# A change to a kernel

A Trainium2 kernel in Tile. Each change is traced through the code before it is run; then its result is given, and at the end why.

## The inputs

The reference program's inputs, by name, type and shape:

~~~text
L0_attn_X: float32 [1, 1024, 256]
L0_attn_ln_w: float32 [256]
L0_attn_ln_b: float32 [256]
L0_attn_W_in: float32 [256, 768]
L0_attn_W_out: float32 [256, 256]
L0_ffn_Wg: float32 [8, 256, 256]
L0_ffn_Wu: float32 [8, 256, 256]
L0_ffn_Wd: float32 [8, 256, 256]
L0_ffn_Ga: float32 [2, 256, 64]
L0_ffn_Gb: float32 [2, 64, 256]
L0_ffn_Ua: float32 [2, 256, 64]
L0_ffn_Ub: float32 [2, 64, 256]
L0_ffn_Da: float32 [2, 256, 64]
L0_ffn_Db: float32 [2, 64, 256]
L0_ffn_Wr: float32 [256, 8]
L0_ffn_temperature: float32 [1]
L1_attn_Wq: float32 [256, 2048]
L1_attn_Wk: float32 [256, 2048]
L1_attn_Wv: float32 [256, 2048]
L1_attn_Wb: float32 [256, 16]
L1_attn_bb: float32 [16]
L1_attn_Wg: float32 [256, 2048]
L1_attn_Wo: float32 [2048, 256]
L1_attn_qconv_w: float32 [2048, 4]
L1_attn_qconv_b: float32 [2048]
L1_attn_kconv_w: float32 [2048, 4]
L1_attn_kconv_b: float32 [2048]
L1_attn_qn_w: float32 [128]
L1_attn_qn_b: float32 [128]
L1_attn_kn_w: float32 [128]
L1_attn_kn_b: float32 [128]
L1_ffn_gate_weight: float32 [16, 256]
L1_ffn_gate_up_weights: float32 [16, 352, 256]
L1_ffn_down_weights: float32 [16, 256, 176]
L1_ffn_shared_gate_up: float32 [704, 256]
L1_ffn_shared_down: float32 [256, 352]
~~~

## The kernel

This version passes the check below. Parts that the changes do not touch are left out, as marked.

~~~python
import math
from contextlib import ExitStack
import concourse.bass as bass
import concourse.tile as tile
from concourse import mybir
from concourse.masks import make_identity
from concourse._compat import with_exitstack
F32, I32, U32 = mybir.dt.float32, mybir.dt.int32, mybir.dt.uint32
AF = mybir.ActivationFunctionType
ALU = mybir.AluOpType
AX = mybir.AxisListType
PSUM = bass.MemoryType.PSUM
P = 128
T = 1024
TT = T // P
HALF = 512
D = 256
KC = D // P
EPS = 1e-5
H = 16
DH = 16
SLOT = 32
ROT = DH // 2
DK = 128
HG = 2
E0, F0, R0, NL = 8, 256, 64, 2
E1, F1, TOP1 = 16, 176, 4
FS = 2 * F1
SP1 = 14
CP, CT = 112, 3
CAP = CP * CT
SLOTS = SP1 * T
SPARE = 16 * T
FD = FS + (E1 - SP1) * F1
FG1 = 4
UNITS = ((0, 2), (2, 2), (4, 4))
L1F = [(lo, min(FG1 * P, FD - lo)) for lo in range(0, FD, FG1 * P)]
FT = F1 - P
UP = 64
GW = 2 * P + UP + FT
SW = KC * GW + 2 * D
S3 = 3
XW, XID, XR = D, D + SP1, D + 16
G_CENTER = 1.0 / math.e
G_LOWER = 0.5 - math.log(4.0 / 3.0)
G_UPPER = 0.5
C_LNW, C_LNB, C_QCW, C_KCW, C_QCB, C_KCB, C_QNW, C_QNB, C_KNW, C_KNB, C_ALL = (
    0, 2, 4, 68, 132, 148, 164, 165, 166, 167, 168,
)
class Net:
    def __init__(self, ctx, tc, a, out):
        self.tc, self.nc, self.a, self.out = tc, tc.nc, a, out
        nc = self.nc
        self.const = ctx.enter_context(tc.tile_pool(name="const", bufs=1))
        self.keep = ctx.enter_context(tc.tile_pool(name="keep", bufs=1))
        self.wpool = ctx.enter_context(tc.tile_pool(name="wts", bufs=2))
        self.small = ctx.enter_context(tc.tile_pool(name="small", bufs=4))
        self.row = ctx.enter_context(tc.tile_pool(name="row", bufs=3))
        self.dram = ctx.enter_context(tc.tile_pool(name="dram", bufs=1, space=bass.MemoryType.DRAM))
        self.x = self.keep.tile([P, TT, D], F32, name="x")
        self.acc = self.keep.tile([P, TT, D], F32, name="acc")
        self.hT = self.keep.tile([P, KC, T], F32, name="hT")
        xin = a["x"].rearrange("(t p) d -> p t d", p=P)
        def load_x(i):
            nc.sync.dma_start(out=self.x[:, 2 * i : 2 * i + 2, :], in_=xin[:, 2 * i : 2 * i + 2, :])
        self.load_x = load_x
        self.cp = self.const.tile([P, C_ALL], F32, name="cp")
# ... lines 68 to 70 left out
        self.ident = self.const.tile([P, P], F32, name="ident")
        make_identity(nc, self.ident)
        self.nhalf = self.const.tile([P, TT], F32, name="nhalf")
        nc.gpsimd.memset(self.nhalf, -0.5)
        self.mv0 = self.const.tile([P, TT, 2], F32, name="mv0")
        self.mvs = self.const.tile([P, 3, TT, 2], F32, name="mvs")
        self.rss = self.const.tile([P, 3, TT], F32, name="rss")
        self.norms = [0] * (TT // 2)
        self.rs0 = self.const.tile([P, TT], F32, name="rs0")
# ... lines 80 to 84 left out
        with tc.tile_pool(name="late", reuse_waits="tile", bufs=1) as late:
            self.w_out = late.tile([P, KC, D], F32, name="w_out")
            self.oT = late.tile([P, H * SLOT // P, T], F32, name="oT")
            with tc.tile_pool(name="awts", reuse_waits="tile", bufs=1) as aw:
                self.w_in = aw.tile([P, KC, 3 * D], F32, name="w_in")
                self.rope = aw.tile([P, TT, 3, ROT], F32, name="rope")
                nc.sync.dma_start(out=self.w_in, in_=a["w_in"].rearrange("(k p) f -> p k f", p=P))
                nc.sync.dma_start(out=self.rope, in_=a["rope"].rearrange("(t p) j c -> p t j c", p=P))
                self.low = aw.tile([NL * R0, 6, D], F32, name="low")
                self.attention0()
            self.experts0()
        with tc.tile_pool(name="route", reuse_waits="tile", bufs=1) as self.route:
# ... lines 97 to 106 left out
        for _ in range(2):
# ... lines 108 to 112 left out
    def load_next(self, after=None):
# ... lines 114 to 117 left out
        w = self.wpool.tile([P, 3 * FG1 * D], F32, tag="w", name=f"w_{kind}_{g}")
        def put(at, n, *shape):
            v = w[:, at : at + n]
            if len(shape) == 2:
                return v.rearrange("p (a b) -> p a b", a=shape[0])
            return v.rearrange("p (a b c) -> p a b c", a=shape[0], b=shape[1])
# ... lines 124 to 162 left out
    def scales(self, srcs):
        nc = self.nc
        n = len(srcs)
        mv = self.small.tile([P, n, 2], F32, tag="mv", name="mv")
        for i, src in enumerate(srcs):
            st = self.small.tile([P, 6], F32, tag="st", name="st")
            nc.vector.bn_stats(st, src)
            nc.vector.bn_aggr(mv[:, i, :], st)
        ve, rs, nb = (self.small.tile([P, n], F32, tag=t, name=t) for t in ("ve", "rs", "nb"))
# ... lines 172 to 175 left out
    def pair(self, v, tp):
        return [v[:, 2 * tp + i, :] for i in range(2)]
    def pinned(self, ins):
        return self.tc.keep_in_program_order(ins)
    def turning(self, ps, tp, acc=None):
        nc, pinned = self.nc, self.pinned
        xs, accs = self.pair(self.x, tp), self.pair(self.acc, tp)
        def small(tag, *shape):
            return self.small.tile([P, 2, *shape], F32, tag=tag, name=tag)
        def stats(mv, i, src):
            st = self.small.tile([P, 6], F32, tag="st", name="st")
            pinned(nc.vector.bn_stats(st, src))
            pinned(nc.vector.bn_aggr(mv[:, i, :], st))
        def scale(mv, rs):
            ve = small("ve")
            pinned(nc.vector.tensor_scalar(ve, mv[:, :, 1], EPS, None, ALU.add))
            nc.gpsimd.tensor_tensor(rs, ve, self.nhalf[:, 0:2], ALU.pow)
        n = self.norms[tp]
# ... lines 194 to 202 left out
        yield
        mv2, rs2 = small("mv", 2), small("rs")
        for i, x in enumerate(xs):
            pinned(nc.vector.scalar_tensor_tensor(x, accs[i], rs[:, i : i + 1], x, ALU.mult, ALU.add))
            yield
            stats(mv2, i, x)
            yield
        scale(mv2, rs2)
        yield
        nb = small("nb")
        pinned(nc.vector.scalar_tensor_tensor(nb, mv2[:, :, 0], -1.0, rs2, ALU.mult, ALU.mult))
        yield
        if n == 2:
            h = self.hrow[:, 2 * tp : 2 * tp + 2, 0:D]
        else:
            h = self.row.tile([P, 2, D], F32, tag="h2", name="h")
        for i, x in enumerate(xs):
            nc.scalar.activation(
                h[:, i, :], x, AF.Identity, scale=rs2[:, i : i + 1], bias=nb[:, i : i + 1]
            )
        ps = (yield) or ps
        self.turn(ps, h, tp)
        yield
    SCALED, NORMED, PIECES = 5, 10, 12
    def turn(self, ps, h, tp):
        nc = self.nc
        pt = ps.tile([P, KC, 2, P], F32, tag="b1", name="pt")
        for i in range(2):
            for k in range(KC):
                nc.tensor.transpose(pt[:, k, i, :], h[:, i, k * P : (k + 1) * P], self.ident)
        nc.scalar.copy(
            self.hT[:, :, 2 * tp * P : (2 * tp + 2) * P], pt.rearrange("p k i t -> p k (i t)")
        )
    def turn_over(self, ps, tts):
        def take(t, n):
            for _ in range(n):
                next(t)
        t = self.turning(ps, tts[0] // 2)
        if tts[0] // 2 % 2 == 0:
            take(t, self.SCALED)
            self.first_pair = t
            return
        first = self.first_pair
        take(first, self.NORMED - self.SCALED)
        take(t, self.SCALED)
        take(first, self.PIECES - self.NORMED)
        take(t, self.PIECES - self.SCALED)
        for t in (first, t):
            self.todo.extend([None, None, lambda ps, t=t: t.send(ps)])
    def shifted(self):
        nc = self.nc
        lost = self.small.tile([P, 3, TT], F32, tag="lost", bufs=1, name="lost")
        shift = self.small.tile([P, TT], F32, tag="shift", bufs=1, name="shift")
        nc.gpsimd.tensor_tensor(lost, self.mvs[:, :, :, 0], self.rss, ALU.mult)
        nc.gpsimd.tensor_tensor(shift, lost[:, 0, :], lost[:, 1, :], ALU.add)
        nc.gpsimd.tensor_tensor(shift, shift, lost[:, 2, :], ALU.add)
        nc.gpsimd.tensor_scalar(shift, shift, -1.0, None, ALU.mult)
        for tt in range(TT):
            x = self.x[:, tt, :]
            self.pinned(nc.scalar.activation(x, x, AF.Identity, bias=shift[:, tt : tt + 1]))
    def catch_up(self, ps, n):
        while self.todo and n > 0:
            step = self.todo.pop(0)
            if step is not None:
                step(ps)
            n -= 1
    def turn_out(self, ps, tts):
        nc = self.nc
        rs, nb = self.scales([self.acc[:, tt, :] for tt in tts])
        outv = self.out.rearrange("(t p) d -> p t d", p=P)
        for i, tt in enumerate(tts):
            x, acc = self.x[:, tt, :], self.acc[:, tt, :]
            nc.scalar.activation(
                acc, acc, AF.Identity, scale=rs[:, i : i + 1], bias=nb[:, i : i + 1]
            )
            nc.vector.tensor_tensor(x, x, acc, ALU.add)
            nc.sync.dma_start(out=outv[:, tt, :], in_=x)
    def merged(self, ps):
        nc = self.nc
        views = self.loaded[0]
        for e in range(NL):
            r = slice(e * R0, (e + 1) * R0)
            for i in range(3):
                pl = ps.tile([P, KC, D], F32, tag="b1", name="pl")
# ... lines 287 to 294 left out
    def normed0(self, tts):
# ... lines 296 to 298 left out
        for i, tt in enumerate(tts):
            st = self.small.tile([P, 6], F32, tag="st", name="st")
            nc.vector.bn_stats(st, self.x[:, tt, :])
            nc.vector.bn_aggr(mv[:, i, :], st)
        ve, rsx = (self.small.tile([P, n], F32, tag=t, name=t) for t in ("ve0", "rsx0"))
# ... lines 304 to 306 left out
        for i, tt in enumerate(tts):
            xn = self.row0.tile([P, D], F32, tag="h", bufs=6, name="xn")
# ... lines 309 to 313 left out
    def normed_by_channel(self, tt, xn, ps):
        nc = self.nc
        pt = ps.tile([P, KC, P], F32, tag="b1", name="pt")
        for k in range(KC):
            nc.tensor.transpose(pt[:, k, :], xn[:, k * P : (k + 1) * P], self.ident)
        for k in range(KC):
            nc.scalar.activation(
                self.hT[:, k, tt * P : (tt + 1) * P], pt[:, k, :], AF.Identity,
                scale=self.cp[:, C_LNW + k : C_LNW + k + 1],
                bias=self.cp[:, C_LNB + k : C_LNB + k + 1],
            )
    def project0(self, tt, ps, qk, va, rotate):
        nc = self.nc
        pq = ps.tile([P, 2 * D], F32, tag="b1", name="pq")
        pv = ps.tile([P, D], F32, tag="b1", name="pv")
# ... lines 329 to 336 left out
        ra = self.row0.tile([P, 2 * H, ROT], F32, tag="ra", bufs=2, name="ra")
        rb = self.row0.tile([P, 2 * H, ROT], F32, tag="rb", bufs=2, name="rb")
# ... lines 339 to 343 left out
        if rotate is not nc.vector:
            turn = self.row0.tile([P, 2 * H, ROT], F32, tag="rc", bufs=2, name="rc")
# ... lines 346 to 352 left out
    def attention0(self):
        nc, tc = self.nc, self.tc
        G = P // SLOT
        NG = H // G
        QT = TT // 2
        with ExitStack() as ctx:
            self.row0 = ctx.enter_context(tc.tile_pool(name="a_row", reuse_waits="tile", bufs=2))
            big = ctx.enter_context(tc.tile_pool(name="a_big", reuse_waits="tile", bufs=1))
            qkp = ctx.enter_context(tc.tile_pool(name="a_qk", reuse_waits="tile", bufs=2))
            pp = ctx.enter_context(tc.tile_pool(name="a_p", reuse_waits="tile", bufs=6))
            ps = ctx.enter_context(tc.tile_pool(name="a_ps", reuse_waits="tile", bufs=7, space=PSUM))
            pso = ctx.enter_context(tc.tile_pool(name="a_pso", reuse_waits="tile", bufs=1, space=PSUM))
            qk = big.tile([P, TT, 2, H, SLOT], F32, name="qk")
            va = big.tile([P, TT, H, SLOT], F32, name="va")
            oT = self.oT
            kT = big.tile([P, NG, T], F32, name="kT")
# ... lines 369 to 373 left out
            def turned(dst, g, j, hf):
                pt = ps.tile([P, QT, P], F32, tag="b1", name="pt")
                for i in range(QT):
                    s = qk[:, hf * QT + i, j, g * G : (g + 1) * G, :].rearrange("p h c -> p (h c)")
                    nc.tensor.transpose(pt[:, i, :], s, self.ident)
                nc.scalar.copy(dst, pt.rearrange("p a b -> p (a b)"))
            def rows(j):
                return slice(j * SLOT, (j + 1) * SLOT)
            def half(hf):
                return slice(hf * HALF, (hf + 1) * HALF)
# ... lines 384 to 386 left out
            def unsigned(n):
                qh, g = steps[n]
                raws[n] = qkp.tile([P, HALF], F32, tag="qT", bufs=2, name=f"qT_{qh}_{g}")
                turned(raws[n], g, 0, qh)
            def signed(n):
                qh, g = steps[n]
                ready[qh, g] = qkp.tile([P, HALF], F32, tag="qTm", name=f"qTm_{qh}_{g}")
                turned(ready[qh, g], g, 0, qh)
            def largest(first):
# ... lines 396 to 398 left out
                for n, (qh, g) in enumerate(steps):
                    raw = raws.pop(n)
                    pm = self.small.tile([P, QT, G, 2], F32, tag="pm", bufs=2, name="pm")
                    for s, (kh, tt, pair) in enumerate(order):
                        if n == 0 and s == len(order) // 2:
                            turned(kT[:, 0, half(1)], 0, 1, 1)
                        scs = [ps.tile([P, HALF], F32, tag="b1", name="sc") for _ in range(2)]
# ... lines 406 to 435 left out
            def gather(n):
                while sums and n > 0:
                    if len(sums) > 1 and n > 1 and sums[0][0] is sums[1][0]:
                        sums.pop(0)
                        sums.pop(0)[0](slice(0, HALF))
                        n -= 2
                        continue
                    do, c = sums.pop(0)
                    if c is not None:
                        do(c)
                    n -= 1
            def attend(qh, g, alone):
                qm = ready.pop((qh, g))
                po = []
                def summed(st, pe):
                    def do(c):
                        if st == 0:
                            po.append(pso.tile([P, HALF], F32, tag="po", name="po"))
                        for j in range(G):
                            nc.tensor.matmul(
                                po[0][rows(j), c], va[:, st, g * G + j, :], pe[j // 2][:, j % 2, c],
                                start=(st == 0), stop=(st == TT - 1 and c.stop == HALF),
                            )
                        if st == TT - 1 and c.stop == HALF:
                            nc.scalar.copy(oT[:, g, half(qh)], po[0])
# ... lines 461 to 464 left out
                def score(sc, st, j):
                    nc.tensor.matmul(
                        sc, kT[rows(j), g, st * P : (st + 1) * P], qm[rows(j), :],
                        start=True, stop=True,
                    )
                scale = 1.0 / math.sqrt(DH)
                for st in range(TT):
                    pe = {}
                    pairs = list(reversed(range(G // 2)))
                    if alone():
                        scs = []
                        for pair in pairs:
                            pe[pair] = pp.tile([P, 2, HALF], F32, tag="pe", name="pe")
                            for i in range(2):
                                scs.append((pair, i, ps.tile([P, HALF], F32, tag="b1", name="sc")))
# ... lines 480 to 487 left out
                    for pair in pairs:
                        pe[pair] = pp.tile([P, 2, HALF], F32, tag="pe", name="pe")
                        for i in range(2):
                            sc = ps.tile([P, HALF], F32, tag="b1", name="sc")
# ... lines 492 to 500 left out
            def finished_slowly():
                for _ in range(6):
                    yield
                for tp in range(QT // 2):
                    cx = self.row.tile([P, 2, H, DH], F32, tag="h2", name="cx")
# ... lines 506 to 513 left out
                    def acc(i):
                        po = ps.tile([P, D], F32, tag="b1", name="po")
                        projected(2 * tp + i, cT[:, :, i, :], po)
# ... lines 517 to 519 left out
            def by_token(tt, dst, ps):
                pt = ps.tile([P, H, SLOT], F32, tag="b1", name="pt")
                for g in range(NG):
                    nc.tensor.transpose(
                        pt[:, g * G : (g + 1) * G, :].rearrange("p h c -> p (h c)"),
                        oT[:, g, tt * P : (tt + 1) * P], self.ident,
                    )
                rec = self.small.tile([P, H, 1], F32, tag="rec", name="rec")
                self.pinned(nc.vector.reciprocal(rec, pt[:, :, DH : DH + 1]))
                self.pinned(
                    nc.vector.tensor_tensor(dst, pt[:, :, 0:DH], rec.to_broadcast([P, H, DH]), ALU.mult)
                )
            def by_channel(cx, ps):
                cx = cx.rearrange("p i h c -> p i (h c)")
                pc = ps.tile([P, KC, 2, P], F32, tag="b1", name="pc")
                for i in range(2):
                    for k in range(KC):
                        nc.tensor.transpose(pc[:, k, i, :], cx[:, i, k * P : (k + 1) * P], self.ident)
                cT = self.row.tile([P, KC, 2, P], F32, tag="cT", bufs=2, name="cT")
                nc.scalar.copy(cT, pc)
                return cT
            def projected(tt, cT, po):
                for k in range(KC):
                    nc.tensor.matmul(
                        po, cT[:, k, :], self.w_out[:, k, :], start=(k == 0), stop=(k == KC - 1)
                    )
                self.pinned(
                    nc.vector.scalar_tensor_tensor(
                        self.acc[:, tt, :], self.x[:, tt, :], self.rs0[:, tt : tt + 1], po,
                        ALU.mult, ALU.add,
                    )
                )
            def finished(qh):
                tps = range(qh * QT // 2, (qh + 1) * QT // 2)
                cxs = {}
                def one(tp, i, ps):
                    if i == 0:
                        cxs[tp] = self.row.tile([P, 2, H, DH], F32, tag="h2", name="cx")
                    by_token(2 * tp + i, cxs[tp][:, i, :, :], ps)
                def two(tp, ps):
                    cxs[tp] = by_channel(cxs[tp], ps)
                def three(tp, ps):
                    cT = cxs.pop(tp)
                    po = ps.tile([P, 2, D], F32, tag="b1", name="po")
                    for i in range(2):
                        projected(2 * tp + i, cT[:, :, i, :], po[:, i, :])
                    self.turn_over(ps, [2 * tp, 2 * tp + 1])
# ... lines 567 to 579 left out
            def project(tt):
                if tt + 1 < TT:
                    self.normed_by_channel(*xns[tt + 1], ps)
                self.project0(tt, ps, qk, va, nc.vector if tt < 6 else nc.gpsimd)
# ... lines 584 to 586 left out
            def beside():
# ... lines 588 to 596 left out
                ve = self.small.tile([P, TT], F32, tag="ve1", bufs=1, name="ve1")
# ... lines 598 to 602 left out
            def pull():
                nonlocal pulled
                pulled += 1
                return next(ahead)
# ... lines 607 to 627 left out
            for _ in after:
                pass
            self.todo.extend(finished(1))
    def first_k(self, pool, sc, n, k):
        nc = self.nc
        sh = [P, TT, n]
        top = pool.tile([P, TT, 8], F32, name="top8")
        for tt in range(TT):
            nc.vector.max(top[:, tt, :], sc[:, tt, :])
        least = top[:, :, k - 1 : k].to_broadcast(sh)
        within = pool.tile(sh, F32, name="within")
        nc.gpsimd.memset(within, 1.0)
        nc.gpsimd.memset(within[:, :, 0:1], 0.0)
        gt, eq, nth = (pool.tile(sh, F32, name=s) for s in ("gt", "eq", "nth"))
        more = pool.tile([P, TT, 1], F32, name="more")
# ... lines 643 to 653 left out
    def by_token(self, pool, ps, w, n):
        nc = self.nc
        wT = pool.tile([n, T], F32, name="wT")
        for hf in range(2):
            pt = ps.tile([n, 4, P], F32, tag="b1", name="pt")
            for i in range(4):
                nc.tensor.transpose(pt[:, i, :], w[:, hf * 4 + i, :], self.ident)
            nc.scalar.copy(wT[:, hf * HALF : (hf + 1) * HALF], pt.rearrange("n a b -> n (a b)"))
        return wT
    def logits(self, ps, wr, n):
        nc = self.nc
        pl = ps.tile([P, TT, n], F32, tag="b1", name="pl")
        for tt in range(TT):
            for k in range(KC):
                nc.tensor.matmul(
                    pl[:, tt, :], self.hT[:, k, tt * P : (tt + 1) * P], wr[:, k, :],
                    start=(k == 0), stop=(k == KC - 1),
                )
        return pl
    def in_dram(self, name, w, n):
        d = self.dram.tile([n, T], F32, name=name)
        self.nc.sync.dma_start(out=d, in_=w)
        return d
    def gated(self, ps, tmp, wg, wu, mid, m, hf, part=None):
# ... lines 678 to 682 left out
        pg = ps.tile([m, n], F32, tag="b1", name="pg")
        pu = ps.tile([m, n], F32, tag="b1", name="pu")
# ... lines 685 to 687 left out
        sg = tmp.tile([m, n], F32, tag="sg", name="sg")
        nc.scalar.activation(sg, pg, AF.Silu)
        nc.vector.tensor_tensor(mid, sg, pu, ALU.mult)
    def down(self, ps, pieces, first, hf=None, then=None, more=None):
        nc = self.nc
        begin, end = (0, TT) if hf is None else (hf * TT // 2, (hf + 1) * TT // 2)
        units = [list(range(tt, tt + 2)) for tt in range(begin, end, 2)]
        for tts in units:
            po = ps.tile([P, len(tts), D], F32, tag="b1", name="po")
            for i, tt in enumerate(tts):
                at = tt - begin
                for n, (left, right) in enumerate(pieces):
                    nc.tensor.matmul(
                        po[:, i, :], left[:, at * P : (at + 1) * P], right,
                        start=(n == 0), stop=(n == len(pieces) - 1),
                    )
            dst = self.acc[:, tts[0] : tts[-1] + 1, :]
            if more is not None:
                nc.vector.tensor_tensor(dst, more[:, tts[0] : tts[-1] + 1, :], po, ALU.add)
            elif first:
                nc.scalar.copy(dst, po)
            else:
                nc.vector.tensor_tensor(dst, dst, po, ALU.add)
            if then is not None:
                then(ps, tts)
    def experts(self, ps, tmp, midp, groups, route, weigh, then):
        nc = self.nc
        def start(g, tiles, hf):
            mid = midp.tile([P, len(tiles), HALF], F32, tag="mid", name=f"mid_{g}_{hf}")
            return g, tiles, hf, mid
        def gates(half, some=slice(None)):
            g, tiles, hf, mid = half
            for i, (wg, wu, right, m, row) in list(enumerate(tiles))[some]:
                self.gated(ps, tmp, wg, wu, mid[0:m, i, :], m, hf)
                self.catch_up(ps, 2)
                if g > 1:
                    weight(half, i)
        def weight(half, i):
            g, tiles, hf, mid = half
            m, row = tiles[i][3:]
            w = weigh(row, m)
            if w is not None:
                v = mid[0:m, i, :]
                nc.vector.tensor_tensor(v, v, w[0:m, hf * HALF : (hf + 1) * HALF], ALU.mult)
        def down(*parts):
            pieces = [
                (mid[0:m, i, :], right)
                for _, tiles, _, mid in parts
                for i, (wg, wu, right, m, row) in enumerate(tiles)
            ]
            g, _, hf, _ = parts[-1]
            last = g == len(groups) - 1
            self.down(ps, pieces, g == 0, hf, then if last else None)
            if hf == 1:
                self.load_next()
        a, b = groups[0](), groups[1]()
        halves = {}
        for hf in range(2):
            for g, tiles in ((0, a), (1, b)):
                halves[g, hf] = start(g, tiles, hf)
                if (g, hf) == (1, 1):
                    gates(halves[g, hf], slice(0, -2))
                    next(route)
                    gates(halves[g, hf], slice(-2, None))
                else:
                    gates(halves[g, hf])
            self.catch_up(ps, len(self.todo))
            if hf == 0:
                next(route)
        for g in range(2):
            for hf in range(2):
# ... lines 759 to 779 left out
    def experts0(self):
        nc, tc, a = self.nc, self.tc, self.a
        with ExitStack() as ctx:
            one = ctx.enter_context(tc.tile_pool(name="b_one", reuse_waits="tile", bufs=1))
            midp = ctx.enter_context(tc.tile_pool(name="b_mid", reuse_waits="tile", bufs=4))
            tmp = ctx.enter_context(tc.tile_pool(name="b_tmp", reuse_waits="tile", bufs=3))
            wp = ctx.enter_context(tc.tile_pool(name="b_w", reuse_waits="tile", bufs=4))
            ps = ctx.enter_context(tc.tile_pool(name="b_ps", reuse_waits="tile", bufs=8, space=PSUM))
            wr = one.tile([P, KC, E0], F32, name="wr")
            nc.sync.dma_start(out=wr, in_=a["e0_wr"].rearrange("(k p) e -> p k e", p=P))
            temp = one.tile([P, 1], F32, name="temp")
            nc.sync.dma_start(out=temp, in_=a["e0_t"].partition_broadcast(P))
            spreads = {}
            def route():
                w = self.router0(one, ps, wr, temp)
                yield
                spreads["all"] = self.in_dram("w0", self.by_token(one, ps, w, E0), E0)
                yield
            def weigh(row, m):
                if row not in spreads:
                    t = wp.tile([P, T], F32, tag="w", name="w")
                    nc.sync.dma_start(out=t, in_=spreads["all"][row, :].partition_broadcast(P))
                    spreads[row] = t
                return spreads[row]
            def group(g):
                wg, wu, wd = self.loaded.pop(0)
                return [
                    (
                        lambda k, e=e, f=f: wg[:, e * KC + k, f * P : (f + 1) * P],
                        lambda k, e=e, f=f: wu[:, e * KC + k, f * P : (f + 1) * P],
                        wd[:, e * KC + f, :], P, 2 * g + e,
                    )
                    for e in range(2) for f in range(F0 // P)
                ]
            groups = [lambda g=g: group(g) for g in range(E0 // 2)]
            self.experts(ps, tmp, midp, groups, route(), weigh, self.turn_over)
    def router0(self, one, ps, wr, temp):
        nc = self.nc
        sh = [P, TT, E0]
        def new(name, shape=sh):
            return one.tile(shape, F32, name=name)
# ... lines 821 to 835 left out
        def normed(v, s):
            nc.vector.tensor_scalar(s, s, 1e-8, None, ALU.max)
            nc.vector.reciprocal(s, s)
            nc.vector.tensor_tensor(v, v, s.to_broadcast(sh), ALU.mult)
        def total(v, name):
            s = new(name, [P, TT, 1])
            nc.vector.tensor_reduce(s, v, AX.X, ALU.add)
            return s
# ... lines 844 to 848 left out
        some = new("some", [P, TT, 1])
# ... lines 850 to 855 left out
    def attention1(self):
        nc, tc, a = self.nc, self.tc, self.a
        C = P
        NC = T // C
        with ExitStack() as ctx:
            one = ctx.enter_context(tc.tile_pool(name="c_one", reuse_waits="tile", bufs=1))
            sp = ctx.enter_context(tc.tile_pool(name="c_st", reuse_waits="tile", bufs=9))
            ps = ctx.enter_context(tc.tile_pool(name="c_ps", reuse_waits="tile", bufs=4, space=PSUM))
            ps2 = ctx.enter_context(tc.tile_pool(name="c_ps2", reuse_waits="tile", bufs=2, space=PSUM))
            idr = one.tile([P, NC, C], F32, name="idr")
            nc.vector.tensor_copy(idr, self.ident.unsqueeze(1).to_broadcast([P, NC, C]))
            wb = one.tile([P, KC, H], F32, name="wb")
            nc.sync.dma_start(out=wb, in_=a["wb"].rearrange("(k p) h -> p k h", p=P))
            bb = one.tile([H, 1], F32, name="bb")
            nc.sync.dma_start(out=bb, in_=a["bb"].unsqueeze(1))
            btok = one.tile([P, NC, H], F32, name="btok")
            rows = self.dram.tile([2, H, T], F32, name="rows")
            two = ctx.enter_context(tc.tile_pool(name="c_two", reuse_waits="tile", bufs=2))
            beta, decay, begin, prod = (
                two.tile([H, NC, C], F32, tag=t, name=s)
                for t, s in (("y", "beta"), ("qg", "decay"), ("sn", "begin"), ("gate", "prod"))
            )
            def flat(v):
                return v.rearrange("h c t -> h (c t)")
            def shares(hf):
                c = slice(hf * HALF, (hf + 1) * HALF)
                pb = ps.tile([H, HALF], F32, tag="b1", name="pb")
                for k in range(KC):
                    nc.tensor.matmul(
                        pb, wb[:, k, :], self.hT[:, k, c], start=(k == 0), stop=(k == KC - 1)
                    )
                nc.scalar.activation(flat(beta)[:, c], pb, AF.Sigmoid, bias=bb)
            nc.gpsimd.memset(begin, 0.0)
            def decays(hf):
                n = slice(hf * NC // 2, (hf + 1) * NC // 2)
                pt = ps.tile([P, NC // 2, H], F32, tag="b1", name="pt")
# ... lines 892 to 904 left out
            def column(at):
                return self.cp[:, at : at + 1]
            def convolved(h, hh, w, cw, cb, nw, nb, z):
                px = ps2.tile([P, T], F32, tag="x2", name="px")
                y = two.tile([P, T], F32, tag="y", name="y")
                def taps(lo, hi):
                    nc.scalar.activation(
                        y[:, lo:hi], px[:, lo:hi], AF.Identity,
                        scale=column(cw + 4 * h + 3), bias=column(cb + h),
                    )
                    for j in range(1, 4):
                        at = max(lo, j)
                        nc.vector.scalar_tensor_tensor(
                            y[:, at:hi], px[:, at - j : hi - j], column(cw + 4 * h + 3 - j),
                            y[:, at:hi], ALU.mult, ALU.add,
                        )
# ... lines 921 to 936 left out
                st = self.small.tile([P, NC, 6], F32, tag="st8", name="st8")
                for hf in range(2):
                    pt = ps.tile([P, 4, P], F32, tag="b1", name="pt")
# ... lines 940 to 945 left out
                def new(name):
                    return self.small.tile([P, NC], F32, tag=name, name=name)
                d, mean, ve, rs, shift = (new(s) for s in ("d8", "mean8", "ve8", "rs8", "shift8"))
                nc.vector.tensor_tensor(d, st[:, :, 1], st[:, :, 4], ALU.subtract)
                nc.vector.scalar_tensor_tensor(mean, d, -0.5, st[:, :, 1], ALU.mult, ALU.add)
# ... lines 951 to 955 left out
                nc.gpsimd.tensor_tensor(rs, ve, self.nhalf, ALU.pow)
                nc.vector.scalar_tensor_tensor(shift, mean, -1.0, rs, ALU.mult, ALU.mult)
                yield
                sn = two.tile([P, NC, P], F32, tag="sn", name="sn")
                for n in range(NC):
                    nc.scalar.activation(
                        sn[:, n, :], pts[n // 4][:, n % 4, :], AF.Identity,
                        scale=rs[:, n : n + 1], bias=shift[:, n : n + 1],
                    )
                yield
                for hf in range(2):
                    pt = ps.tile([P, 4, P], F32, tag="b1", name="pt")
                    for i in range(4):
                        nc.tensor.transpose(pt[:, i, :], sn[:, hf * 4 + i, :], self.ident)
                    nc.scalar.activation(
                        z[:, hf * HALF : (hf + 1) * HALF], pt.rearrange("p a b -> p (a b)"),
                        AF.Identity, scale=column(nw), bias=column(nb),
                    )
                yield
            groups = {}
            def begin_group(g):
                wq, wk, wv, wg, wo = self.loaded.pop(0)
                og = two.tile([P, HG, T], F32, tag="og", name="og")
                vb = two.tile([P, NC, HG, DK], F32, tag="vb", name="vb")
                groups[g] = (wq, wk, wv, wg, wo, og, vb)
            def values(g):
                wv, vb = groups[g][2], groups[g][6]
                for n in range(0, NC, 2):
                    pv = ps.tile([P, 2, HG, DK], F32, tag="b1", name="pv")
# ... lines 985 to 998 left out
            def enter(h):
# ... lines 1000 to 1003 left out
                kn = two.tile([P, T], F32, tag="kn", name="kn")
                qn = two.tile([P, T], F32, tag="qn", name="qn")
                dec = two.tile([P, NC, C], F32, tag="dec", name="dec")
                spread = two.tile([P, 2, T], F32, tag="spread", name="spread")
                gate = two.tile([P, T], F32, tag="gate", name="gate")
# ... lines 1009 to 1012 left out
                def gated(hf):
                    c = slice(hf * HALF, (hf + 1) * HALF)
                    pg = ps.tile([P, HALF], F32, tag="b1", name="pg")
                    for k in range(KC):
                        nc.tensor.matmul(
                            pg, wg[:, k, hh * DK : (hh + 1) * DK], self.hT[:, k, c],
                            start=(k == 0), stop=(k == KC - 1),
                        )
                    nc.scalar.activation(gate[:, c], pg, AF.Silu)
# ... lines 1022 to 1064 left out
            def tok(n):
                return slice(n * C, (n + 1) * C)
            def attend(h):
# ... lines 1068 to 1070 left out
                qg = two.tile([P, T], F32, tag="qg", name="qg")
# ... lines 1072 to 1074 left out
                def chunks(hf):
                    return enumerate(range(hf * 4, hf * 4 + 4))
                def by_token(hf):
                    pk = ps.tile([P, 4, DK], F32, tag="b1", name="pk")
                    for i, n in chunks(hf):
                        nc.tensor.transpose(pk[:, i, :], kn[:, tok(n)], self.ident)
                    ke = kes[hf] = two.tile([P, 4, DK], F32, tag="ke", name="ke")
                    nc.vector.tensor_tensor(
                        ke, pk, dec[:, hf * 4 : hf * 4 + 4, C - 1 : C].to_broadcast([P, 4, DK]), ALU.mult
                    )
                def within(hf):
                    nonlocal state
                    psc = ps.tile([P, 4, C], F32, tag="b1", name="psc")
                    for i, n in chunks(hf):
                        nc.tensor.matmul(psc[:, i, :], kn[:, tok(n)], qn[:, tok(n)], start=True, stop=True)
                    pr = prs[hf] = two.tile([P, 4, C], F32, tag="pr", name="pr")
                    nc.vector.tensor_tensor(pr, psc, dec[:, hf * 4 : hf * 4 + 4, :], ALU.mult)
                    pkv = ps.tile([P, 4, DK], F32, tag="b1", name="pkv")
# ... lines 1093 to 1098 left out
                    for i, n in chunks(hf):
                        if n == NC - 1:
                            continue
                        new = sp.tile([P, DK], F32, tag="state", name="state")
# ... lines 1103 to 1110 left out
                def gathered(hf):
                    po = ps.tile([P, 4, C], F32, tag="b1", name="po")
# ... lines 1113 to 1125 left out
                if h == H - 1:
# ... lines 1127 to 1136 left out
                    sums = [ps2.tile([P, 2, HALF], F32, tag="x2", name="sums") for _ in range(2)]
# ... lines 1138 to 1164 left out
            for _ in enter(0):
                pass
            for h in range(H):
                ahead = enter(h + 1) if h + 1 < H else iter(())
                for _ in attend(h):
                    next(ahead, None)
                for _ in ahead:
                    pass
                if h >= 1:
                    self.empty(h - 1)
    def ways(self):
        nc = self.nc
        def new(name, *shape, dtype=F32):
            return self.route.tile([P, *shape], dtype, name=name)
# ... lines 1179 to 1182 left out
        self.slots = self.dram.tile([SLOTS, XR], F32, name="slots")
        self.sums = [self.dram.tile([T, D], F32, name=f"sums_{i}") for i in range(2)]
# ... lines 1185 to 1200 left out
        for tt in range(TT):
# ... lines 1202 to 1205 left out
    def slot_rows(self, e):
        return self.slots[e * T : e * T + CAP, :].rearrange("(i p) c -> p i c", p=CP)
    def empty(self, n):
        nc = self.nc
        if n < SP1:
            self.pinned(nc.sync.dma_start(out=self.slot_rows(n), in_=self.blank[0:CP, :, :]))
        if n < TT:
            for d in self.sums:
                self.pinned(nc.sync.dma_start(out=d[n * P : (n + 1) * P, :], in_=self.blank[:, 0, 0:D]))
    def experts1(self):
        nc, tc, a = self.nc, self.tc, self.a
        with ExitStack() as ctx:
            def pool(name, bufs, **more):
                return ctx.enter_context(tc.tile_pool(name=name, reuse_waits="tile", bufs=bufs, **more))
            one, midp, tmp, wp = pool("d_one", 1), pool("d_mid", 1), pool("d_tmp", 3), pool("d_w", 1)
            sw, xsp, tp_, sp, small = (
                pool("d_sw", 2), pool("d_xs", 3), pool("d_xt", 2), pool("d_s", 3), pool("d_small", 2)
            )
            mk = pool("d_mk", 4)
            ps = pool("d_ps", 8, space=PSUM)
            wr = one.tile([P, KC, E1], F32, name="wr")
            nc.sync.dma_start(out=wr, in_=a["e1_wrT"].rearrange("(k p) e -> p k e", p=P))
            rems = [one.tile([P, CAP], F32, name=f"rem_{i}") for i in range(3)]
# ... lines 1229 to 1231 left out
            def load(t):
                lo, n = t * S3, min(S3, SP1 - t * S3)
                w = sw.tile([P, S3, SW], F32, tag="sw", name=f"sw_{t}")
                nc.sync.dma_start(
                    out=w[:, 0:n, :], in_=a["e1_s"][lo : lo + n].rearrange("e p c -> p e c")
                )
                triples[t] = w
            def weights(e):
                w = triples[e // S3][:, e % S3, :]
                return (
                    w[:, 0 : KC * GW].rearrange("p (k f) -> p k f", k=KC),
                    w[:, KC * GW :].rearrange("p (f d) -> p f d", f=2),
                )
            def behind(ins, others):
                for name in others:
                    info = mybir.DependencyInfo(mybir.DependencyClass.Sync, mybir.DependencyReason.DATA)
                    tc.add_manual_dep(ins.ins, name, info, reason="the same rows")
            w = one.tile([P, TT, E1], F32, name="w")
            chosen = one.tile([P, TT, E1], F32, name="chosen")
            within = one.tile([P, TT, E1], F32, name="within")
            nc.gpsimd.memset(within, 1.0)
            nc.gpsimd.memset(within[:, :, 0:1], 0.0)
            place = one.tile([P, TT, TOP1], I32, name="place")
            counts = one.tile([P, len(UNITS), E1], F32, name="counts")
            def routed(u):
# ... lines 1257 to 1259 left out
                def new(name, *shape):
                    return small.tile([P, TT // 2, *shape], F32, tag=name, name=name)[:, 0:N]
                v, c = w[:, n, :], chosen[:, n, :]
                pl = ps.tile(sh, F32, tag="b1", name="pl")
# ... lines 1264 to 1300 left out
                pr = ps.tile(sh, F32, tag="b1", name="pr")
# ... lines 1302 to 1336 left out
            def crowded():
                pc = ps.tile([P, E1], F32, tag="b1", name="pc")
                for u in range(len(UNITS)):
                    nc.tensor.matmul(
                        pc, self.ones, counts[:, u, :], start=(u == 0), stop=(u == len(UNITS) - 1)
                    )
                most = one.tile([P, 1], F32, name="most")
                nc.vector.tensor_reduce(most, pc[:, 0:SP1], AX.X, ALU.max)
                over = one.tile([P, 1], I32, name="over")
                nc.vector.tensor_scalar(over, most, float(CAP), None, ALU.is_gt)
                return nc.values_load(
                    over[0:1, 0:1], min_val=0, max_val=1,
                    skip_runtime_bounds_check_because="the result of a comparison",
                )
            spread = {}
            def spreads():
                n = E1 - SP1
                wT = one.tile([n, T], F32, name="wT")
                for hf in range(2):
                    pt = ps.tile([n, 4, P], F32, tag="b1", name="pt")
# ... lines 1357 to 1360 left out
                for lo in range(FS // P * P, FD, P):
                    m = min(P, FD - lo)
                    t = wp.tile([P, T], F32, name=f"w_{lo}")
# ... lines 1364 to 1371 left out
            def group(g):
                gT, uT, dT = self.loaded.pop(0)
                begin, rows = L1F[g]
                for i in range(-(-rows // P)):
                    lo = begin + i * P
                    m = min(P, begin + rows - lo)
                    tiles.append((
                        lambda k, i=i, m=m: gT[:, k, i * P : i * P + m],
                        lambda k, i=i, m=m: uT[:, k, i * P : i * P + m],
                        dT[0:m, i, :], m, lo,
                    ))
            group(0)
            mids = [
                midp.tile([P, -(-FD // P), HALF], F32, name=f"mid_{hf}") for hf in range(2)
            ]
            def gates(i, hf, part=None):
                wg, wu, right, m, lo = tiles[i]
                self.gated(ps, tmp, wg, wu, mids[hf][0:m, i, :], m, hf, part)
# ... lines 1390 to 1403 left out
                gates(i, 0, late)
            self.catch_up(ps, len(self.todo))
            group(1)
            gates(FG1, 0)
            next(units[2])
            for i in range(FG1 + 1, len(tiles)):
                gates(i, 0)
            gates(0, 1)
            next(units[2])
            gates(1, 1)
            spreads()
            gates(2, 1)
            full = crowded()
            for i in range(3, len(tiles)):
                gates(i, 1)
            self.shifted()
            def weighted(hf):
                for i, (wg, wu, right, m, lo) in enumerate(tiles):
                    if lo in spread:
                        v = mids[hf][0:m, i, :]
                        nc.vector.tensor_tensor(
                            v, v, spread[lo][0:m, hf * HALF : (hf + 1) * HALF], ALU.mult
                        )
            def products(hf):
                return [(mids[hf][0:m, i, :], right) for i, (wg, wu, right, m, lo) in enumerate(tiles)]
            def silu_times(g, pg, pu, mid):
                nc.scalar.activation(g, pg, AF.Silu)
                nc.vector.tensor_tensor(mid, g, pu, ALU.mult)
            def gated(e, right, n, mid, rem):
                wg, _ = weights(e)
                outs = []
                for lo, m in ((0, P), (P, P), (2 * P, UP + FT)):
                    p = ps.tile([m, n], F32, tag="b1", name="pe")
# ... lines 1437 to 1441 left out
                g = sp.tile([P, 2, CAP], F32, tag="g", name="g")
# ... lines 1443 to 1445 left out
            def to_slots():
                rows, marks, turned, inner, added = {}, {}, {}, {}, {}
                def fetch(e):
                    rows[e] = xsp.tile([CP, CT, XR], F32, tag="xs", name="xs")
                    nc.sync.dma_start(out=rows[e], in_=self.slot_rows(e))
                def turn(e):
                    xT = turned[e] = tp_.tile([P, KC, CAP], F32, tag="xT", name="xT")
                    for k in range(KC):
                        pt = ps.tile([P, CAP], F32, tag="b1", name="pt")
# ... lines 1455 to 1463 left out
                    share = mk.tile([CP, CT, 1], F32, tag="share", name="share")
                    number = mk.tile([CP, CT, 1], I32, tag="number", name="number")
# ... lines 1466 to 1469 left out
                def middle(e):
                    mid = sp.tile([P, CAP], F32, tag="mid", name="mid")
                    inner[e] = mid, rems[e % 3]
                    xT = turned.pop(e)
                    gated(e, lambda k: xT[:, k, :], CAP, mid, rems[e % 3])
                def out(e):
                    share, number = marks.pop(e)
                    wd = weights(e)[1]
                    ys = sp.tile([CP, CT, D], F32, tag="ys", name="ys")
                    for lo in range(0, CT, 2):
                        n = min(2, CT - lo)
                        po = ps.tile([CP, n, D], F32, tag="b1", name="po")
                        for i in range(n):
                            c = slice((lo + i) * CP, (lo + i + 1) * CP)
                            for f in range(2):
                                nc.tensor.matmul(
                                    po[:, i, :], inner[e][f][:, c], wd[:, f, :],
                                    start=(f == 0), stop=(f == 1),
                                )
                        for i in range(n):
                            nc.scalar.activation(
                                ys[:, lo + i, :], po[:, i, :], AF.Copy,
                                scale=share[:, lo + i, :],
                            )
                    for i in range(CT):
                        sent = nc.gpsimd.indirect_dma_start(
                            out=self.sums[e % 2][:, :],
                            out_offset=bass.IndirectOffsetOnAxis(
                                ap=number[:, i, :].bitcast(U32), axis=0
                            ),
                            in_=ys[:, i, :], in_offset=None, bounds_check=T - 1,
                            oob_is_err=False, compute_op=ALU.add,
                        )
                        tc.declare_no_dep(
                            sent.ins, group=f"added_{e}", reason="an expert has a token once"
                        )
                        tc.add_to_no_dep_group(f"added_{e}", sent.ins)
                        behind(sent, added.get(e - 2, ()))
                        added.setdefault(e, []).append(sent.ins.name)
                fetch(0)
                load(0)
                fetch(1)
                fetch(2)
                load(1)
                turn(0)
                for e in range(SP1):
                    if e + 1 < SP1:
                        turn(e + 1)
                    if e + 3 < SP1:
                        fetch(e + 3)
                    middle(e)
                    if e > 0:
                        out(e - 1)
                    if e in (3, 4):
                        weighted(e - 3)
                    if e > 0 and e % S3 == 0 and (e // S3 + 1) * S3 < SP1:
                        load(e // S3 + 1)
                out(SP1 - 1)
                last = (SP1 - 1) % 2
                halves = [slice(hf * TT // 2, (hf + 1) * TT // 2) for hf in range(2)]
                pairs = [slice(tp * 2, tp * 2 + 2) for tp in range(TT // 2)]
                got = self.hT.rearrange("p k t -> p (k t)").rearrange("p (t d) -> p t d", d=D)
                other = self.hrow[:, :, 0:D]
                def fetched(dst, which, tts, e):
                    rows = slice(tts.start * P, tts.stop * P)
                    read = nc.sync.dma_start(
                        out=dst[:, tts, :],
                        in_=self.sums[which][rows, :].rearrange("(t p) d -> p t d", p=P),
                    )
                    behind(read, added[e])
                for tts in halves:
                    fetched(other, 1 - last, tts, SP1 - 2)
                for tts in pairs:
                    fetched(got, last, tts, SP1 - 1)
                def plus(dst, x, y):
                    nc.vector.tensor_tensor(dst, x, y, ALU.add)
                acc = self.acc
                self.down(ps, products(0), True, 0, None, other)
                for tts in pairs[:2]:
                    plus(acc[:, tts, :], acc[:, tts, :], got[:, tts, :])
                    self.turn_out(ps, [tts.start, tts.start + 1])
                for tts in pairs[2:]:
                    plus(other[:, tts, :], other[:, tts, :], got[:, tts, :])
                self.down(ps, products(1), True, 1, lambda ps, tts: self.turn_out(ps, tts), other)
            def to_all():
                for hf in range(2):
                    weighted(hf)
                    self.down(ps, products(hf), True, hf)
                for e in range(SP1):
                    if e % S3 == 0:
                        load(e // S3)
                    wd = weights(e)[1]
                    for q in range(TT // 2):
                        n = 2 * P
                        mid = sp.tile([P, CAP], F32, tag="mid", name="mid")
                        rem = rems[(TT // 2 * e + q) % 3]
                        gated(e, lambda k: self.hT[:, k, q * n : (q + 1) * n], n, mid[:, 0:n], rem)
                        for i in range(2):
                            tt = 2 * q + i
                            po = ps.tile([P, D], F32, tag="b1", name="po")
                            for f, left in enumerate((mid, rem)):
                                nc.tensor.matmul(
                                    po, left[:, i * P : (i + 1) * P], wd[:, f, :],
                                    start=(f == 0), stop=(f == 1),
                                )
                            acc = self.acc[:, tt, :]
                            nc.vector.scalar_tensor_tensor(
                                acc, po, self.hrow[:, tt, XW + e : XW + e + 1], acc, ALU.mult, ALU.add
                            )
                for tp in range(TT // 2):
                    self.turn_out(ps, [2 * tp, 2 * tp + 1])
# ... lines 1581 to 1585 left out
def sandwich_kernel(ctx: ExitStack, tc: tile.TileContext, a, out):
    Net(ctx, tc, a, out)
def _rope_table():
    import numpy as np
    f = np.float32
    inv = (f(1.0) / np.power(f(10000.0), np.arange(0, ROT, 2, dtype=f) / f(ROT))).astype(f)
    ang = (np.arange(T, dtype=f)[:, None] * inv[None, :]).astype(f)
    t = np.zeros((T, 3, ROT), f)
    t[:, 0, :] = np.repeat(np.cos(ang), 2, axis=-1)
    t[:, 1, : ROT // 2] = np.sin(ang)
    t[:, 2, : ROT // 2] = -np.sin(ang)
    return t
# ... lines 1598 to 1600 left out
    def swap(v):
        return v.transpose(0, 2, 1)
    def by_channel(v):
        return v.reshape(H, DK, -1).transpose(1, 0, 2).reshape(DK, -1)
# ... lines 1605 to 1617 left out
    slots = np.zeros((SP1, P, SW), f)
# ... lines 1619 to 1643 left out
def kernel(**inputs):
# ... lines 1645 to 1648 left out
    aps = {
        k: nc.dram_tensor(f"in_{k}", v.shape, mybir.dt.from_np(v.dtype), kind="ExternalInput").ap()
        for k, v in arrays.items()
    }
    out = nc.dram_tensor("out_y", (T, D), F32, kind="ExternalOutput").ap()
# ... lines 1654 to 1658 left out
~~~

## The check

Each version is built for the chip and then run in the instruction-level simulator with its race detector on. The run must end, and the outputs must be finite and agree with the reference within bounds. A version can fail by a data race, a semaphore race, a deadlock, NaN or inf, wrong values, a read of memory that it has not written, or a refusal by the build. The simulator fills memory that was never written with NaN and refuses most reads of bytes that still belong to an earlier tile. Tile gives a tile its slot at its first write; tiles of one tag take their slots in the order in which the code first writes them, while other ready work may be reordered; a deadlock over slots is found when the kernel is built. The race detector takes semaphore waits and drains, with what follows from them, as order. Queue order serves between TensorE's matmuls and transposes, except in the row-tile case below; on another engine it does not order a compute instruction's write after an earlier compute instruction's read, whatever the distance. It also counts as data races, when nothing orders them, two engines on one PSUM bank and 32-partition quadrant, reads included; two matmuls from different row tiles of one tiling mode into one bank and quadrant; and two Pool instructions in which different Q7 cores both read or both write the same 16 partitions, the cores being counted from each operand's start partition. A wait on an engine's compute instruction covers its earlier compute instructions. Most reads of SBUF or PSUM bytes last written under another tensor's name are refused, padding included.

## Change 1, to the kernel above

~~~diff
--- before.py
+++ after.py
@@ -251,15 +251,16 @@
             self.todo.extend([None, None, lambda ps, t=t: t.send(ps)])
     def shifted(self):
         nc = self.nc
-        lost = self.small.tile([P, 3, TT], F32, tag="lost", bufs=1, name="lost")
-        shift = self.small.tile([P, TT], F32, tag="shift", bufs=1, name="shift")
+        lost = self.route.tile([P, 3, TT], F32, name="lost")
+        shift = self.route.tile([P, TT], F32, name="shift")
         nc.gpsimd.tensor_tensor(lost, self.mvs[:, :, :, 0], self.rss, ALU.mult)
         nc.gpsimd.tensor_tensor(shift, lost[:, 0, :], lost[:, 1, :], ALU.add)
         nc.gpsimd.tensor_tensor(shift, shift, lost[:, 2, :], ALU.add)
         nc.gpsimd.tensor_scalar(shift, shift, -1.0, None, ALU.mult)
-        for tt in range(TT):
+        def add(tt):
             x = self.x[:, tt, :]
-            self.pinned(nc.scalar.activation(x, x, AF.Identity, bias=shift[:, tt : tt + 1]))
+            nc.scalar.activation(x, x, AF.Identity, bias=shift[:, tt : tt + 1])
+        return add
     def catch_up(self, ps, n):
         while self.todo and n > 0:
             step = self.todo.pop(0)
@@ -1416,7 +1417,7 @@
             full = crowded()
             for i in range(3, len(tiles)):
                 gates(i, 1)
-            self.shifted()
+            shift = self.shifted()
             def weighted(hf):
                 for i, (wg, wu, right, m, lo) in enumerate(tiles):
                     if lo in spread:
@@ -1522,6 +1523,8 @@
                         out(e - 1)
                     if e in (3, 4):
                         weighted(e - 3)
+                    if 0 <= e - 3 < TT:
+                        shift(e - 3)
                     if e > 0 and e % S3 == 0 and (e // S3 + 1) * S3 < SP1:
                         load(e // S3 + 1)
                 out(SP1 - 1)
@@ -1552,6 +1555,8 @@
                     plus(other[:, tts, :], other[:, tts, :], got[:, tts, :])
                 self.down(ps, products(1), True, 1, lambda ps, tts: self.turn_out(ps, tts), other)
             def to_all():
+                for tt in range(TT):
+                    shift(tt)
                 for hf in range(2):
                     weighted(hf)
                     self.down(ps, products(hf), True, hf)
~~~

### Trace

1. The hunks, in order.
- Hunk 1a: `lost` [P, 3, 8] and `shift` [P, 8], both fp32, move from pool `small` (tags "lost" and "shift", bufs=1) to `self.route` (bufs=1, `reuse_waits="tile"`), without explicit tags.
- Hunk 1b: the loop of eight ScalarE activations on `self.x[:, tt, :]` becomes the closure `add(tt)`, which `shifted` returns. The `pinned` wrapper is dropped.
- Hunk 2: `shift = self.shifted()` in `experts1` keeps the closure. The four GpSimd instructions stay at this place.
- Hunk 3: the expert loop of `to_slots` calls `shift(e - 3)` when `0 <= e - 3 < TT`.
- Hunk 4: `to_all` begins with `shift(tt)` for tt from 0 to 7.
- No PSUM tile, no DMA and no manual semaphore is touched.

2. Is `self.route` open where `shifted` and `add` run? The pool is opened by `with tc.tile_pool(name="route", reuse_waits="tile", bufs=1) as self.route:`. The body of that block is left out. The printed lines give this much: `ways` allocates through `self.route.tile`, and `experts1` works on `self.slots`, `self.sums` and `self.hrow`. `self.hrow` is assigned in no printed line, and `empty` uses `self.blank` during `attention1`. `attention0` and `experts0` are called before the block, so the later phases follow from that point on. The printed lines fit `experts1` running inside the block, but the call itself is not printed. This stays a small open risk of a refusal.

3. Tags in `route`. With bufs=1, two tiles of one tag share one slot, and the second waits for the release of the first. The new tiles are called "lost" and "shift", two different names, so `lost` and `shift` do not wait on each other. `shifted` is called once, which gives one tile of each name. Could a tile from `ways` carry the same name? Those `new(...)` calls are left out. The printed users name `hrow`, `blank` and `ones`. The "shift8" tile in `convolved` belongs to `small`. No printed line collides.

4. Space. `lost` holds 3 × 8 × 4 = 96 bytes a partition and `shift` holds 8 × 4 = 32 bytes. The same two tiles leave `small`, which is opened on `ctx` and lives for the whole kernel. They enter a pool that lives for a shorter span. The peak does not grow beyond padding, so no sum is needed.

5. Who writes the new tiles before they are read?
- `nc.gpsimd.tensor_tensor(lost, self.mvs[:, :, :, 0], self.rss, ALU.mult)` writes all 3 × 8 columns of `lost`.
- `nc.gpsimd.tensor_tensor(shift, lost[:, 0, :], lost[:, 1, :], ALU.add)` writes all 8 columns of `shift`.
- The two later instructions update `shift` in place.

Every `add(tt)` reads one column `shift[:, tt : tt + 1]` with tt in 0..7, which is written data under the name "shift". All operands are in SBUF and start at partition 0 with 128 partitions. They are legal for GpSimd, and each Q7 core keeps its own 16 partitions. The bytes may earlier have served another pool. The first access is a write, and Tile gives the slot at that write.

6. The closure and its names. Inside `shifted`, `add` captures the tile `shift` and `nc`. Inside `experts1`, the name `shift` is the function. Does a nested function rebind it? `to_slots` and `to_all` only call it, and `turn(e)` prints `share` and `number` as its locals. An assignment in a nested function would be local to that function in any case. The call `shift(e - 3)` therefore reaches `add`.

7. The loop in `to_slots`, with SP1 = 14, so e runs from 0 to 13.
- e = 0, 1, 2: e − 3 = −3, −2, −1, no call.
- e = 3: `add(0)`. e = 4: `add(1)`.
- e = 7: `add(4)`.
- e = 10: `add(7)`.
- e = 11, 12, 13: e − 3 = 8, 9, 10 is not below TT = 8, no call.

Each of the eight token tiles is shifted exactly once. `to_all` also shifts 0..7 once.

8. Could both functions run and shift x twice? The lines that call `to_slots` and `to_all` are left out. `full = crowded()` is a loaded comparison `most > CAP`, with values 0 or 1. Both functions end by calling `turn_out` on all eight tiles, and `turn_out` does `nc.vector.tensor_tensor(x, x, acc, ALU.add)` in place. Running both would already add `acc` twice in the passing version. So the two are alternatives, and one shift per tile happens on either path.

9. Does anything read x between the old place and the new place? After `self.shifted()` the printed code runs `weighted`, `fetch`, `load`, `turn`, `middle`, `out`, `gated` and `down`. They read `mids`, `spread`, the slot rows, the weights, `hT` and `hrow`. The printed readers of `self.x` are `turn_out`, `turning`, `normed0` and `projected`. Pending `turning` steps are drained earlier by `self.catch_up(ps, len(self.todo))`. In `to_slots` the first `turn_out` comes after `out(SP1 - 1)`, later in the code than `add(7)` at e = 10. In `to_all` the shifts come first. Each `turn_out` thus sees the shifted tile, and the values are the same as before.

10. Order without `pinned`. `add(tt)` reads and writes `x[:, tt, :]` and reads `shift`. These are ordinary tile accesses, so Tile draws the read-after-write edge from the last GpSimd write of `shift`. It draws another from `add(tt)` to the VectorE add in `turn_out`, which the output DMA follows. The pin fixed only the place in the ScalarE queue. The printed neighbours there are the Silu activations of `middle(e)` and the `AF.Copy` activations of `out(e - 1)`. They touch PSUM tiles, `g` and `ys`, but not x. The Identity activation here touches no `b1` tile, and its operands `x` and `shift` were last written before the branch, so it cannot close a cycle over the `b1` slots.

11. Crossing into the conditional block. `shift` is now written before the branch and read inside either arm, so its release has to come after the block. This explains the move. The tile now sits in a `reuse_waits="tile"` pool like `one`, `midp` and `wp`, and no second tile of its tag needs the slot. `mids`, `spread` and `rems` are written outside and read inside from pools of that kind. A Tile `If` is scheduled as one unit that is not interleaved with outside instructions, so the GpSimd writes stand before the block. An Identity between Silus may cost a table load at most. The Trainium skill, in "ScalarE: Activation LUTs", says that identity is in every set.

12. Weighing. No step found a certain fault. The riskiest new access is the ScalarE read of `shift[:, tt : tt + 1]` inside the branch together with the in-place write of x. It is closed by the full write `nc.gpsimd.tensor_tensor(shift, lost[:, 0, :], lost[:, 1, :], ALU.add)` before the branch and by the bound `0 <= e - 3 < TT`, which covers all eight tiles before any `turn_out`. What remains is a possible refusal tied to the unprinted scope of `route`. The version should pass.

Verdict before the run: it passes the check (chance of passing: 88 in 100).

### Result

The version passed the check. It also gave the right result on a Trainium2 chip.

## Why change 1 passed

A near version deadlocked:

~~~text
DeadlockException: Deadlock detected!
Tile shift_9251 (needed by I-9253, InstTensorTensor from kernel.py::257) is waiting for a slot of tag 'shift' (without tag= or offset=, a tile's tag is its name) of pool 'small' (bufs=1); all of that tag's slots are held by shift_8334.
If the tiles on a line above must be live at the same time, raise bufs= for their tag or give some of them another tag.
  line 1661, in kernel: with tile.TileContext(nc) as tc:
~~~

From that version to this one:

~~~diff
--- before.py
+++ after.py
@@ -252,15 +252,14 @@
     def shifted(self):
         nc = self.nc
-        lost = self.small.tile([P, 3, TT], F32, tag="lost", bufs=1, name="lost")
-        shift = self.small.tile([P, TT], F32, tag="shift", bufs=1, name="shift")
+        lost = self.route.tile([P, 3, TT], F32, name="lost")
+        shift = self.route.tile([P, TT], F32, name="shift")
         nc.gpsimd.tensor_tensor(lost, self.mvs[:, :, :, 0], self.rss, ALU.mult)
         nc.gpsimd.tensor_tensor(shift, lost[:, 0, :], lost[:, 1, :], ALU.add)
         nc.gpsimd.tensor_tensor(shift, shift, lost[:, 2, :], ALU.add)
         nc.gpsimd.tensor_scalar(shift, shift, -1.0, None, ALU.mult)
-        for tt in range(TT):
+        def add(tt):
             x = self.x[:, tt, :]
-            yield
-            self.pinned(nc.scalar.activation(x, x, AF.Identity, bias=shift[:, tt : tt + 1]))
-        yield
+            nc.scalar.activation(x, x, AF.Identity, bias=shift[:, tt : tt + 1])
+        return add
     def catch_up(self, ps, n):
         while self.todo and n > 0:
@@ -1419,6 +1418,5 @@
             for i in range(3, len(tiles)):
                 gates(i, 1)
-            shifting = self.shifted()
-            next(shifting)
+            shift = self.shifted()
             def weighted(hf):
                 for i, (wg, wu, right, m, lo) in enumerate(tiles):
@@ -1526,6 +1524,6 @@
                     if e in (3, 4):
                         weighted(e - 3)
-                    if e >= 3:
-                        next(shifting, None)
+                    if 0 <= e - 3 < TT:
+                        shift(e - 3)
                     if e > 0 and e % S3 == 0 and (e // S3 + 1) * S3 < SP1:
                         load(e // S3 + 1)
@@ -1558,6 +1556,6 @@
                 self.down(ps, products(1), True, 1, lambda ps, tts: self.turn_out(ps, tts), other)
             def to_all():
-                for _ in self.shifted():
-                    pass
+                for tt in range(TT):
+                    shift(tt)
                 for hf in range(2):
                     weighted(hf)
~~~

The place most likely to break was the single slot of the `shift` tile, which is now written before the branch and read in both arms. The rule comes from the message: without `tag=` or `offset=` a tile's tag is its name, and a tag with bufs=1 has one slot, so two tiles of that tag that must be live at the same time deadlock.

In the near version `shifting = self.shifted()` with `next(shifting)` allocated a first tile, likely shift_8334. Its readers were traced later, by `next(shifting, None)` in `to_slots`. `to_all` then ran `for _ in self.shifted():`, which executed the allocation again. That second tile is likely shift_9251, and I-9253 is likely its first write, `nc.gpsimd.tensor_tensor(shift, lost[:, 0, :], lost[:, 1, :], ALU.add)`. The first tile was likely held until the conditional block ended. The message does not name `lost`; all readers of its first tile precede the branch.

This version calls `shift = self.shifted()` once and hands `add` to both arms, so `shift(tt)` and `shift(e - 3)` allocate nothing. The original kernel had the same `tag="shift", bufs=1` line, and its single call protected it. `route` also has bufs=1, so the move adds no slot; a single call with `add` called in the arms and the tiles left in `small` was not run. `0 <= e - 3 < TT` gives e = 3 to 10, eight tiles, each shifted once before `turn_out`.

The trace in hindsight. Step 3 decided it: "`shifted` is called once, which gives one tile of each name." Step 12 ranked the read of `shift` as riskiest instead.

Steps 2, 3 and 8 rested on left-out lines: the scope of `route`, the names in `ways`, and the calls of the two arms. Step 11's remark that `rems` is written outside the branch did too, and its "This explains the move" was a guess that no run shows.

The build settles that `route` is open there and that no name in it blocks the slot. Which arm ran, in the simulator or on the chip, is not shown.

To carry over. When a helper that allocates a tile in a bufs=1 tag is split so that its later work runs inside the arms of a conditional, count how often the allocating line is traced. A second call in one arm asks for the slot that the first tile may still hold.
